# A change to a kernel

A Trainium2 kernel in raw Bass. Each change is traced through the code before it is run; then its result is given, and at the end why.

## The inputs

The reference program's inputs, by name, type and shape:

~~~text
x: float32 [8, 128, 128, 128]
L0_conv_Wq: float32 [128, 128]
L0_conv_bq: float32 [128]
L0_conv_Wk: float32 [128, 128]
L0_conv_bk: float32 [128]
L0_conv_Wv: float32 [128, 128]
L0_conv_bv: float32 [128]
L0_conv_W1: float32 [256, 128]
L0_conv_b1: float32 [256]
L0_conv_W2: float32 [128, 256]
L0_conv_b2: float32 [128]
L1_conv_w_conv1_pw: float32 [128, 128, 1, 1]
L1_conv_b_conv1_pw: float32 [128]
L1_conv_w_conv1_dw: float32 [128, 1, 3, 3]
L1_conv_b_conv1_dw: float32 [128]
L1_conv_w_conv2_g: float32 [16, 8, 3, 3]
L1_conv_b_conv2_g: float32 [16]
L1_conv_w_conv2_pw: float32 [16, 8, 1, 1]
L1_conv_b_conv2_pw: float32 [16]
L1_conv_w_conv211: float32 [16, 128, 1, 1]
L1_conv_b_conv211: float32 [16]
L1_conv_attgamma: float32 [1, 16, 1, 1]
L1_conv_ga1: float32 [1, 128, 1, 1]
L1_conv_selfb: float32 [1, 16, 128]
L1_conv_selfw: float32 [1, 16, 2304]
~~~

## The kernel

This version passes the check below. Parts that the changes do not touch are left out, as marked.

~~~python
from contextlib import ExitStack
import concourse.bass as bass
from concourse import mybir
FP32 = mybir.dt.float32
FP32R = mybir.dt.float32r
ALU = mybir.AluOpType
ACT = mybir.ActivationFunctionType
AXIS_X = mybir.AxisListType.X
C = 128
H = W = 128
GS = 8
WIN = GS * GS
HID = 256
BANK = 512
TILES_PER_IMAGE = H // GS
PAIRS = W // GS // 2
HALF = W // 2
ROWS = 16
BANDS_PER_IMAGE = H // ROWS
PAD = 2
WP = W + 2
XROWS = ROWS + 4
EROWS = ROWS + 2
CHUNK_ROWS = BANK // W
CHUNKS = ROWS // CHUNK_ROWS
PW_CHUNKS = XROWS // CHUNK_ROWS
TAPS = 9
NSET = 16
Q = CHUNKS * TAPS
PRODUCTS = 12
TAP_BUFFERS = 4
HALVES = ((0, 10), (10, 18))
VECTOR_MERGES = tuple(TAPS * j + t for j in range(CHUNKS) for t in (0, 2)) + (4, 22)
POOL_MERGES = tuple(TAPS * j + 6 for j in range(CHUNKS))
OPS = [op for q in range(Q) for op in [("product", q)] + [("merge", q - 2)] * (q - 2 in VECTOR_MERGES)]
OP_COUNT = {op: i + 1 for i, op in enumerate(OPS)}
PARTNERS = {q + 1 for q in VECTOR_MERGES + POOL_MERGES}
TERMS = [q for q in range(Q) if q not in PARTNERS]
VECTOR_TERMS = [q for q in TERMS if q not in POOL_MERGES]
TERM_SLOT = {q: q + (7 if q in POOL_MERGES else 3 if q in VECTOR_MERGES else 1) for q in TERMS}
FIRST_TERM = [min((TERM_SLOT[q], q) for q in TERMS if q // TAPS == j)[1] for j in range(CHUNKS)]
LAST_TERM = [max((TERM_SLOT[q], q) for q in TERMS if q // TAPS == j)[1] for j in range(CHUNKS)]
TERM_COUNT = {q: i + 1 for i, q in enumerate(sorted(VECTOR_TERMS, key=lambda q: (TERM_SLOT[q], q)))}
BACK_SLOTS = [TERM_SLOT[LAST_TERM[j]] + 2 for j in range(CHUNKS)]
ATT_HIGH, ATT_LOW = 23.2, 25
CONV_SLOTS = 18
COEFFICIENT_SLOT = 21
PW_SLOTS = [25, 27, 29, 31, 33]
def at_least(engine, semaphore, value):
    if isinstance(value, int) and value <= 0:
        return
    engine.wait_ge(semaphore, value)
def pipelined(engine, steps, parts, step):
    def peeled(s):
        step([s - k if 0 <= s - k < steps else None for k in range(parts)], s % 2)
    for s in range(4):
        peeled(s)
    with engine.Fori(2, steps // 2) as i:
        for s in range(2):
            step([i * 2 + (s - k) for k in range(parts)], s)
    for s in range(steps, steps + parts - 1):
        peeled(s)
def window_pair(image_rows, pair):
    return image_rows[:, :, 2 * GS * pair:2 * GS * (pair + 1)].rearrange("c h (w v) -> c w h v", w=2)
def score_window(slot, half):
    group, odd = divmod(slot, 2)
    return 4 * group + ((3, 1) if odd else (0, 2))[half]
def windows(in_window_order):
    return in_window_order.rearrange("c w (h v) -> c w h v", v=GS)
def mix_tokens(nc, x, x2, Wq, bq, Wk, bk, Wv, bv, W1, b1, W2, b2):
# ... lines 71 to 73 left out
    with ExitStack() as ctx:
        def sb(name, shape, dt=FP32):
            return ctx.enter_context(nc.sbuf_tensor(name, shape, dt))
        def bank(name, banks=1):
            return ctx.enter_context(nc.psum_tensor(name, [C, banks * BANK], FP32))
        def sem(name):
            return ctx.enter_context(nc.semaphore(name))
        raw = sb("raw", [C, 7, C])
        wT = sb("wT", [C, 7, C])
        ident = sb("ident", [C, C])
        bias_q, bias_k, bias_v, bias_2 = (sb(f"bias_{n}", [C, 1]) for n in "qkv2")
        bias_1 = sb("bias_1", [C, 2])
# ... lines 86 to 100 left out
        xo = [sb(f"xo{p}", [C, GS, W]) for p in range(2)]
        ring = [bank(f"ring{p}") for p in range(2)]
        ps_s = bank("ps_s")
        ps_ta = bank("ps_ta", 2)
        ps_w2 = bank("ps_w2", 2)
        loaded = sem("loaded")
        ident_zero, ident_ready = sem("ident_zero"), sem("ident_ready")
# ... lines 108 to 110 left out
        x_in = [sem(f"x_in{p}") for p in range(2)]
# ... lines 112 to 117 left out
        def input_count(m, p):
            return (m - p) // 2 * 16 + 16 if isinstance(m, int) else (m - p) * 8 + 16
        def half(t, h):
            return t[:, :, HALF * h:HALF * (h + 1)]
        def x_tile(n):
            first = (n % TILES_PER_IMAGE) * GS
            return x[bass.ds(n // TILES_PER_IMAGE, 1), :, bass.ds(first, GS), :].rearrange("b c h w -> (b c) h w")
        def x2_tile(n):
            first = (n % TILES_PER_IMAGE) * GS + PAD
            return x2[bass.ds(n // TILES_PER_IMAGE, 1), :, bass.ds(first, GS), :].rearrange("b c h w -> (b c) h w")
        with nc.Block() as block:
            @block.sync
            def _(sp):
# ... lines 131 to 134 left out
                for m in range(2):
                    sp.dma_start(bias_1[:, m:m + 1], b1[m * C:(m + 1) * C].rearrange("(c a) -> c a", a=1)).then_inc(loaded, 16)
                sp.dma_start(xt[0][:, :, :], x_tile(0)).then_inc(x_in[0], 16)
                sp.dma_start(xt[1][:, :, :], x_tile(1)).then_inc(x_in[1], 16)
                sp.wait_ge(zeros_ready, 1)
                for r in (0, H + PAD):
                    sp.dma_start(x2[:, :, r:r + PAD, :].rearrange("b c h w -> c b (h w)"), zero_rows[:, :, :]).then_inc(zeros_stored, 16)
                def load_and_store(n, p, uses, more=True):
                    if more:
                        sp.wait_ge(x1_ready, 2 * n + 2)
                        sp.dma_start(xt[p][:, :, :], x_tile(n + 2)).then_inc(x_in[p], 16)
                    sp.wait_ge(xo_ready, 2 * n + 2)
                    sp.dma_start(x2_tile(n), xo[p][:, :, :]).then_inc(stored[p], 16)
# ... lines 148 to 156 left out
            def _(pool):
                nc.gpsimd.memset(ident[:, :], 0.0).then_inc(ident_zero, 1)
                pool.wait_ge(ident_zero, 1)
                nc.gpsimd.affine_select(out=ident[:, :], in_=ident[:, :], compare_op=ALU.not_equal, fill=1.0, base=0,
                                        pattern=[[-1, C]], channel_multiplier=1).then_inc(ident_ready, 1)
                nc.gpsimd.memset(zero_rows[:, :, :], 0.0).then_inc(zeros_ready, 1)
                nc.gpsimd.memset(probsT[:, :, :], 0.0).then_inc(zeros_ready, 1)
            @block.tensor
            def _(pe):
                pe.wait_ge(loaded, 16 * 13)
                pe.wait_ge(ident_ready, 1)
                for i in range(7):
                    if i >= 2:
                        pe.wait_ge(wt_ready, i - 1)
                    nc.tensor.matmul(ring[i % 2][:, 0:C], raw[:, i, :], ident[:, :], is_transpose=True,
                                     start=True, stop=True).then_inc(wt_done, 1)
                pe.wait_ge(wt_ready, 7)
                def project(m, p, which):
                    if which == 0:
                        at_least(pe, x_in[p], input_count(m, p))
                    for h in range(2):
                        if which == 0 and isinstance(m, int) and m == 1:
                            pe.wait_ge(qkv_ready, 5 + h)
                        elif which == 0:
                            at_least(pe, gelu_ready, 4 * m - 5 + h)
                        else:
                            pe.wait_ge(qkv_ready, 6 * m + 1 + h)
                        nc.tensor.matmul(ring[h][:, :], wT[:, which, :], half(xt[p], h), start=True, stop=True).then_inc(qkv_done, 1)
                def values(m, p):
                    pe.wait_ge(xw_ready, m + 1)
                    for h in range(2):
                        pe.wait_ge(qkv_ready, 6 * m + 3 + h)
                        for j in range(PAIRS // 2):
                            mm = nc.tensor.matmul(ring[h][:, C * j:C * (j + 1)], xw[:, PAIRS * h + 2 * j:PAIRS * h + 2 * j + 2, :], wT[:, 2, :],
                                                  start=(j == 0), stop=(j == PAIRS // 2 - 1), skip_group_check=True)
                        mm.then_inc(qkv_done, 1)
                def window_scores(m):
                    pe.wait_ge(qkv_ready, 6 * m + 4)
                    at_least(pe, centred, m)
                    for a in range(2):
                        for j in range(PAIRS):
                            w = score_window(j, a)
                            mm = nc.tensor.matmul(ps_s[WIN * a:WIN * (a + 1), WIN * j:WIN * (j + 1)],
                                                  q_sb[:, w, :], k_sb[:, w, :],
                                                  start=(j == 0), stop=(j == PAIRS - 1), skip_group_check=True)
                    mm.then_inc(s_done, 1)
                def transpose_probs(n):
                    pe.wait_ge(probs_ready, n + 1)
                    at_least(pe, x1_ready, 2 * n - 1)
                    for g in range(PAIRS // 2):
                        mm = nc.tensor.matmul(ps_ta[:, C * g:C * (g + 1)], probs[:, 2 * g:2 * g + 2, :], ident[:, :],
                                              is_transpose=True, start=True, stop=True)
                    mm.then_inc(t_done, 1)
                def attend(n, p):
                    pe.wait_ge(probsT_ready, n + 1)
                    pe.wait_ge(qkv_ready, 6 * n + 6)
                    for h in range(2):
                        out = ps_ta[:, BANK * h:BANK * (h + 1)].rearrange("c (h w) -> c h w", h=GS)
                        for j in range(PAIRS // 2):
                            pair = h * PAIRS // 2 + j
                            mm = nc.tensor.matmul(window_pair(out, j), vT[p][:, pair, :], probsT[:, pair, :],
                                                  start=(j == 0), stop=(j == PAIRS // 2 - 1), skip_group_check=True)
                        mm.then_inc(av_done, 1)
                def mlp_up(n, front):
                    pe.wait_ge(x1_ready, 2 * n + 2)
                    for h in range(2):
                        for m in range(2):
# ... lines 224 to 229 left out
                            nc.tensor.matmul(ring[m][:, :], wT[:, 3 + m, :], x1[:, 4 * h:4 * h + 4, :],
                                             start=True, stop=True).then_inc(w1_done, 1)
                def mlp_down(n):
                    for h in range(2):
                        pe.wait_ge(gelu_ready, 4 * n + 2 + 2 * h)
                        at_least(pe, xo_ready, 2 * n - 1 + h)
                        for m in range(2):
                            mm = nc.tensor.matmul(ps_w2[:, BANK * h:BANK * (h + 1)], wT[:, 5 + m, :], hidden[:, h, m, :],
                                                  start=(m == 0), stop=(m == 1))
                        mm.then_inc(w2_done, 1)
                def step(items, p):
                    m, n = items
                    if m is not None:
                        project(m, p, 0)
                        project(m, p, 1)
                    if n is not None:
                        transpose_probs(n)
                    if m is not None:
                        values(m, p)
                    if n is not None:
                        attend(n, 1 - p)
                    if m is not None:
                        window_scores(m)
                    if n is not None:
                        mlp_up(n, m is not None)
                        mlp_down(n)
                pipelined(pe, tiles, 2, step)
            @block.scalar
            def _(act):
                act.wait_ge(loaded, 16 * 13)
                act.wait_ge(zeros_ready, 2)
                def step(items, p):
                    m, n = items
                    if m is not None:
                        at_least(act, s_done, m)
                        for i, (dst, bias) in enumerate(((q_sb, bias_q), (k_sb, bias_k))):
                            for h in range(2):
                                act.wait_ge(qkv_done, 6 * m + 2 * i + h + 1)
                                nc.scalar.activation(windows(dst[:, PAIRS * h:PAIRS * (h + 1), :]),
                                                     ring[h][:, :].rearrange("c (h w v) -> c w h v", h=GS, v=GS),
                                                     ACT.Identity, bias=bias[:, 0:1]).then_inc(qkv_ready, 1)
                    if n is not None:
                        act.wait_ge(t_done, n + 1)
                        at_least(act, av_done, 2 * n)
                        low = ps_ta[WIN:C, 0:BANK].rearrange("l (g b k) -> l g b k", b=2, k=WIN)
                        nc.scalar.activation(probsT[0:WIN, :, 0:WIN], ps_ta[0:WIN, 0:BANK].rearrange("l (j k) -> l j k", k=WIN), ACT.Copy)
                        for b in range(2):
                            a = nc.scalar.activation(probsT[WIN:C, b:PAIRS:2, WIN:C], low[:, :, 1 - b, :], ACT.Copy)
                        a.then_inc(probsT_ready, 1)
                    if m is not None:
                        for h in range(2):
                            act.wait_ge(qkv_done, 6 * m + 5 + h)
                            nc.scalar.activation(vT[p][:, 4 * h:4 * h + 4, :], ring[h][:, :].rearrange("c (h w) -> c h w", h=4),
                                                 ACT.Copy).then_inc(qkv_ready, 1)
                    if n is not None:
                        at_least(act, w2_done, 2 * n)
                        for h in range(2):
                            for i in range(2):
                                act.wait_ge(w1_done, 4 * n + 2 * h + i + 1)
                                nc.scalar.activation(hidden[:, h, i, :], ring[i][:, :], ACT.Gelu,
                                                     bias=bias_1[:, i:i + 1]).then_inc(gelu_ready, 1)
                    if m is not None:
                        act.wait_ge(centred, m + 1)
                        at_least(act, probs_ready, m)
                        nc.scalar.activation(expd[:, :, :], scores[:, :, :], ACT.Exp, scale=scale).then_inc(exp_done, 1)
                pipelined(act, tiles, 2, step)
            @block.vector
            def _(dve):
# ... lines 298 to 300 left out
                def stores_done(n, p):
                    if isinstance(n, int):
                        at_least(dve, stored[p], (n - p) // 2 * 16)
                    else:
                        dve.wait_ge(stored[p], (n - p) * 8)
                def step(items, p):
                    m, n = items
                    if m is not None:
                        dve.wait_ge(x_in[p], input_count(m, p))
                        at_least(dve, qkv_done, 6 * m)
                        nc.vector.tensor_copy(windows(xw[:, :, :]), xt[p][:, :, :].rearrange("c h (w v) -> c w h v", v=GS)).then_inc(xw_ready, 1)
                    if n is not None:
                        at_least(dve, w1_done, 4 * n)
                        at_least(dve, xo_ready, 2 * n)
                        for h in range(2):
                            dve.wait_ge(av_done, 2 * n + h + 1)
                            nc.vector.scalar_tensor_tensor(
                                out=half(x1, h), in0=ps_ta[:, BANK * h:BANK * (h + 1)].rearrange("c (h w) -> c h w", h=GS),
                                scalar=bias_v[:, 0:1], in1=half(xt[1 - p], h), op0=ALU.add, op1=ALU.add).then_inc(x1_ready, 1)
                    if m is not None:
                        s = ps_s[:, :].rearrange("k (j l) -> k j l", l=WIN)
                        dve.wait_ge(s_done, m + 1)
                        nc.vector.reduce_max(row_max[:, :], s, AXIS_X).then_inc(maxed, 1)
                        dve.wait_ge(maxed, m + 1)
                        at_least(dve, exp_done, m)
                        nc.vector.tensor_tensor(scores[:, :, :], s, row_max[:, :].unsqueeze(2).to_broadcast([C, PAIRS, WIN]),
                                                ALU.subtract).then_inc(centred, 1)
                    if n is not None:
                        stores_done(n, 1 - p)
                        for h in range(2):
                            dve.wait_ge(w2_done, 2 * n + h + 1)
                            nc.vector.scalar_tensor_tensor(
                                out=xo[1 - p][:, 4 * h:4 * h + 4, :], in0=ps_w2[:, BANK * h:BANK * (h + 1)].rearrange("c (h w) -> c h w", w=W),
                                scalar=bias_2[:, 0:1], in1=x1[:, 4 * h:4 * h + 4, :], op0=ALU.add, op1=ALU.add).then_inc(xo_ready, 1)
                    if m is not None:
                        dve.wait_ge(exp_done, m + 1)
                        nc.vector.reduce_sum(row_sum[:, :], expd[:, :, :], AXIS_X).then_inc(summed, 1)
                        dve.wait_ge(summed, m + 1)
                        nc.vector.reciprocal(row_inv[:, :], row_sum[:, :]).then_inc(inverted, 1)
                        dve.wait_ge(inverted, m + 1)
                        at_least(dve, t_done, m)
                        nc.vector.tensor_tensor(probs[:, :, :], expd[:, :, :], row_inv[:, :].unsqueeze(2).to_broadcast([C, PAIRS, WIN]),
                                                ALU.mult).then_inc(probs_ready, 1)
                pipelined(dve, tiles, 2, step)
def convolve(nc, x2, out, w_pw, b_pw, w_dw, b_dw, w_g, b_g, w_att, b_att, w_211, b_211, gamma, ga1, selfb, selfw):
    images = out.shape[0]
    bands = images * BANDS_PER_IMAGE
    SLOTS = 2 * TAPS + 1
    with ExitStack() as ctx:
        ctx.enter_context(nc.allow_non_contiguous_dma(reason="small transposed weights"))
        def sb(name, shape, dt=FP32):
            return ctx.enter_context(nc.sbuf_tensor(name, shape, dt))
        def bank(name, banks=1):
            return ctx.enter_context(nc.psum_tensor(name, [C, banks * BANK], FP32))
        def sem(name):
            return ctx.enter_context(nc.semaphore(name))
        ident = sb("ident2", [C, C])
        pw_raw = sb("pw_raw", [C, C])
        pwT = sb("pwT", [C, C])
        bias_pw, bias_dw = sb("bias_pw", [C, 1]), sb("bias_dw", [C, 1])
        dw = sb("dw", [C, TAPS])
# ... lines 362 to 371 left out
        ga_row = sb("ga_row", [C, C])
        basis = sb("basis", [C, SLOTS, C], FP32R)
        flag_top, flag_bottom = sb("flag_top", [C, bands]), sb("flag_bottom", [C, bands])
        bias_top, bias_bottom = sb("bias_top", [C, bands]), sb("bias_bottom", [C, bands])
        xin = [sb(f"xin{p}", [C, XROWS, WP]) for p in range(2)]
        e0 = [sb(f"e0_{p}", [C, XROWS, WP]) for p in range(2)]
        enh = [sb(f"enh{p}", [C, 2, EROWS, WP]) for p in range(2)]
        enh_x = sb("enh_x", [C, ROWS, W])
        tap_sb = [sb(f"tap{i}", [C, HALVES[0][1], W]) for i in range(TAP_BUFFERS)]
        h_sb = sb("h_sb", [C, BANK])
        h_up = sb("h_up", [C, BANK])
        h_prod = sb("h_prod", [C, BANK])
        att_hi = sb("att_hi", [C, BANK], FP32R)
        att_lo = sb("att_lo", [C, BANK], FP32R)
        att = [sb(f"att{p}", [C, CHUNKS, BANK], FP32R) for p in range(2)]
        products = sb("products", [C, PRODUCTS, 2, BANK])
        summedT = [sb(f"summedT{i}", [C, BANK]) for i in range(2)]
        out_sb = sb("out_sb", [C, ROWS, W])
        ps_k = [bank(f"ps_k{i}", 2) for i in range(2)]
        ps_t = [bank(f"ps_t{i}") for i in range(2)]
        ps_f = bank("ps_f")
        ps_m = bank("ps_m")
        loaded, zeroed, ident_ready = sem("loaded2"), sem("zeroed"), sem("ident_ready2")
        mask_step, setup_step, pwT_done, basis_ready = sem("mask_step"), sem("setup_step"), sem("pwT_done"), sem("basis_ready")
        flags_ready = sem("flags_ready")
        x_in = [sem(f"band_in{p}") for p in range(2)]
        pw_done, e0_ready = sem("pw_done"), sem("e0_ready")
        conv_done, h_ready, moved, h_prod_ready = sem("conv_done"), sem("h_ready"), sem("moved"), sem("h_prod_ready")
        att_done, att_hi_ready, att_lo_ready = sem("att_done"), sem("att_hi_ready"), sem("att_lo_ready")
        att_in = [sem(f"att_in{p}") for p in range(2)]
        tap_ready, dw_done, enh_ready, enh_x_ready = sem("tap_ready"), sem("dw_done"), sem("enh_ready"), sem("enh_x_ready")
        swapped = [[sem(f"swapped{p}_{h}") for h in range(2)] for p in range(2)]
        k_done, product_ready, term_done = sem("k_done"), sem("product_ready"), sem("term_done")
        pool_merged, pool_term_done = sem("pool_merged"), sem("pool_term_done")
        sum_done, sumT_ready, back_done, out_ready = sem("sum_done"), sem("sumT_ready"), sem("back_done"), sem("out_ready")
        stored = [sem(f"chunk_stored{j}") for j in range(CHUNKS)]
        LOADS = 7 + CHUNKS * 5 + CHUNKS + 4 * 2
        ring_memory = products[:, :, :, :].rearrange("c a s n -> c (a s n)")
        sw_raw = ring_memory[:, 0:2 * TAPS * C]
        basis_full = ring_memory[:, 2 * TAPS * C:2 * TAPS * C + SLOTS * C].rearrange("c (s n) -> c s n", n=C)
        def rounds(n, p, each):
            return (n - p) // 2 * each if isinstance(n, int) else (n - p) * (each // 2)
        def x_band(n):
            return x2[bass.ds(n // BANDS_PER_IMAGE, 1), :, bass.ds((n % BANDS_PER_IMAGE) * ROWS, XROWS), :].rearrange("b c h w -> (b c) h w")
        def out_chunk(n, j):
            first = (n % BANDS_PER_IMAGE) * ROWS + CHUNK_ROWS * j
            return out[bass.ds(n // BANDS_PER_IMAGE, 1), :, bass.ds(first, CHUNK_ROWS), :].rearrange("b c h w -> (b c) h w")
        with nc.Block() as block:
            @block.sync
            def _(sp):
                sp.wait_ge(zeroed, 1)
                count = [0]
                def load(dst, src):
                    sp.dma_start(dst, src).then_inc(loaded, 16)
                    count[0] += 1
                def column(v):
                    return v.rearrange("(c a) -> c a", a=1)
# ... lines 429 to 448 left out
                def swap_channels(m, p, h):
                    sp.wait_ge(enh_ready, 2 * m + h + 1)
                    lo, hi = HALVES[h]
                    for i in range(2):
                        sp.dma_start(enh[p][i:C:2, 1, lo:hi, :], enh[p][1 - i:C:2, 0, lo:hi, :]).then_inc(swapped[p][h], 16)
                def loads(m, p):
                    at_least(sp, enh_x_ready, m - 1)
                    sp.dma_start(xin[p][:, :, 1:W + 1], x_band(m)).then_inc(x_in[p], 16)
                def attention_rows(m, p):
                    sp.wait_ge(att_hi_ready, m + 1)
                    for block_row, src in ((0, att_hi), (1, att_hi), (2, att_lo), (3, att_lo)):
                        if block_row == 2:
                            sp.wait_ge(att_lo_ready, m + 1)
                        for j in range(CHUNKS):
                            sp.dma_start(att[p][32 * block_row:32 * block_row + NSET, j, :].bitcast(FP32),
                                         src[32 * j:32 * j + NSET, :].bitcast(FP32)).then_inc(att_in[p], 16)
                def store(n, j):
                    sp.wait_ge(out_ready, CHUNKS * n + j + 1)
                    sp.dma_start(out_chunk(n, j), out_sb[:, CHUNK_ROWS * j:CHUNK_ROWS * (j + 1), :]).then_inc(stored[j], 16)
                def step(items, p):
                    l, m, n, o = items
                    b = 1 - p
                    if n is not None:
                        swap_channels(n, p, 1)
                    if o is not None:
                        store(o, CHUNKS - 1)
                    if l is not None:
                        loads(l, p)
                    if n is not None:
                        store(n, 0)
                    if m is not None:
                        swap_channels(m, b, 0)
                        attention_rows(m, b)
                    if n is not None:
                        store(n, 1)
                        store(n, 2)
# ... lines 485 to 488 left out
            def _(pool):
# ... lines 490 to 500 left out
                nc.gpsimd.memset(g_mask[:, :], 1.0)
                nc.gpsimd.memset(ident[:, :], 0.0).then_inc(zeroed, 1)
                pool.wait_ge(zeroed, 1)
                nc.gpsimd.affine_select(out=ident[:, :], in_=ident[:, :], compare_op=ALU.not_equal, fill=1.0, base=0,
                                        pattern=[[-1, C]], channel_multiplier=1).then_inc(ident_ready, 1)
                nc.gpsimd.affine_select(out=g_mask[:, :], in_=g_mask[:, :], compare_op=ALU.is_ge, fill=0.0, base=0,
# ... lines 507 to 515 left out
                def add_tap(m, p, h, t):
                    lo, hi = HALVES[h]
                    add = (TAPS - 1) * h + t - 1
                    pool.wait_ge(tap_ready, 2 * TAPS * m + TAPS * h + t + 1)
                    at_least(pool, dw_done, 2 * (TAPS - 1) * m + add)
                    own = enh[p][:, 0, lo:hi, 1:W + 1]
                    nc.gpsimd.tensor_tensor(own, own, tap_sb[add % TAP_BUFFERS][:, 0:hi - lo, :], ALU.add).then_inc(dw_done, 1)
                def add_input(n, p):
                    pool.wait_ge(dw_done, 2 * (TAPS - 1) * (n + 1))
                    at_least(pool, sum_done, CHUNKS * n)
                    nc.gpsimd.tensor_tensor(enh_x[:, :, :], enh[p][:, 0, 1:ROWS + 1, 1:W + 1],
                                            xin[p][:, 2:ROWS + 2, 1:W + 1], ALU.add).then_inc(enh_x_ready, 1)
                def merge(n, index):
                    q = POOL_MERGES[index]
                    pool.wait_ge(product_ready, len(OPS) * n + OP_COUNT["product", q + 1])
                    lead = products[:, q % PRODUCTS, :, :]
                    nc.gpsimd.tensor_tensor(lead, lead, products[:, (q + 1) % PRODUCTS, :, :], ALU.add).then_inc(pool_merged, 1)
                def step(items, p):
                    l, m, n, o = items
                    b = 1 - p
                    def taps(h, first, last):
                        if m is not None:
                            for t in range(first, last):
                                add_tap(m, b, h, t)
                    if o is not None:
                        merge(o, 3)
                    taps(0, 1, 3)
                    if n is not None:
                        add_input(n, p)
                        merge(n, 0)
                    taps(0, 3, 7)
                    if n is not None:
                        merge(n, 1)
                    taps(0, 7, TAPS)
                    taps(1, 1, 4)
                    if n is not None:
                        merge(n, 2)
                    taps(1, 4, TAPS)
                pipelined(pool, bands, 4, step)
            @block.tensor
            def _(pe):
                pe.wait_ge(loaded, 16 * (LOADS))
                pe.wait_ge(ident_ready, 1)
                nc.tensor.matmul(ps_m[:, 0:C], pw_raw[:, :], ident[:, :], is_transpose=True, start=True, stop=True).then_inc(pwT_done, 1)
                pe.wait_ge(basis_ready, 1)
                def pointwise(m, p, c):
                    if c == 0:
                        pe.wait_ge(x_in[p], rounds(m, p, 16) + 16)
                        at_least(pe, att_lo_ready, m)
                    else:
                        pe.wait_ge(e0_ready, PW_CHUNKS * m + c)
                    nc.tensor.matmul(ps_m[:, :], pwT[:, :], xin[p][:, CHUNK_ROWS * c:CHUNK_ROWS * (c + 1), 1:W + 1],
                                     start=True, stop=True).then_inc(pw_done, 1)
                def group_taps(m, p, first, last):
                    for i in range(first, last):
                        t, j = divmod(i, CHUNKS)
                        if i == 0:
                            pe.wait_ge(e0_ready, PW_CHUNKS * m + PW_CHUNKS)
                        dy, dx = divmod(t, 3)
                        r = 1 + CHUNK_ROWS * j + dy
                        mm = nc.tensor.matmul(ps_m[32 * j:32 * j + 32, :], gT[:, t, :], xin[p][:, r:r + CHUNK_ROWS, dx:dx + W],
                                              start=(t == 0), stop=(t == TAPS - 1))
                        if i == TAPS * CHUNKS - 1:
                            mm.then_inc(conv_done, 1)
                def coefficients(m):
                    pe.wait_ge(h_prod_ready, m + 1)
                    nc.tensor.matmul(ps_m[:, :], attA[:, :, :], h_prod[:, :], start=True, stop=False)
                    nc.tensor.matmul(ps_m[:, :], attB[:, :, :], h_sb[:, :], start=False, stop=True).then_inc(att_done, 1)
                def basis_kernels(n, p, q):
                    j, t = divmod(q, TAPS)
                    if q >= 2:
                        pe.wait_ge(product_ready, len(OPS) * n + OP_COUNT["product", q - 2])
                    else:
                        at_least(pe, product_ready, len(OPS) * (n - 1) + OP_COUNT["product", q + Q - 2])
                    for s in range(2):
                        mm = nc.tensor.matmul(ps_k[q % 2][:, BANK * s:BANK * (s + 1)], basis[:, 2 * t + s, :], att[p][:, j, :],
                                              start=True, stop=True)
                    mm.then_inc(k_done, 1)
                def add_term(n, q):
                    j = q // TAPS
                    if q in POOL_MERGES:
                        pe.wait_ge(pool_merged, len(POOL_MERGES) * n + POOL_MERGES.index(q) + 1)
                    else:
                        kind = "merge" if q in VECTOR_MERGES else "product"
                        pe.wait_ge(product_ready, len(OPS) * n + OP_COUNT[kind, q])
                    if q == FIRST_TERM[j]:
                        at_least(pe, sumT_ready, CHUNKS * n + j - 1)
                    for s in range(2):
                        for r in range(CHUNK_ROWS):
                            mm = nc.tensor.matmul(ps_t[j % 2][:, C * r:C * (r + 1)], products[:, q % PRODUCTS, s, C * r:C * (r + 1)],
                                                  ident[:, :], is_transpose=True, start=(q == FIRST_TERM[j] and s == 0 and r == 0),
                                                  stop=False, skip_group_check=True)
                    mm.then_inc(pool_term_done if q in POOL_MERGES else term_done, 1)
                    if q == LAST_TERM[j]:
                        if j == 0:
                            pe.wait_ge(enh_x_ready, n + 1)
                        for r in range(CHUNK_ROWS):
                            mm = nc.tensor.matmul(ps_t[j % 2][:, C * r:C * (r + 1)], enh_x[:, CHUNK_ROWS * j + r, :], ident[:, :],
                                                  is_transpose=True, start=False, stop=(r == CHUNK_ROWS - 1), skip_group_check=True)
                        mm.then_inc(sum_done, 1)
                def back(n, p, j):
                    at_least(pe, out_ready, CHUNKS * n + j)
                    nc.tensor.matmul(ps_f[:, :], basis[:, SLOTS - 1, :], att[p][:, j, :], start=True, stop=False, skip_group_check=True)
                    pe.wait_ge(sumT_ready, CHUNKS * n + j + 1)
                    for r in range(CHUNK_ROWS):
                        mm = nc.tensor.matmul(ps_f[:, C * r:C * (r + 1)], summedT[j % 2][:, C * r:C * (r + 1)], ident[:, :],
                                              is_transpose=True, start=False, stop=(r == CHUNK_ROWS - 1), skip_group_check=True)
                    mm.then_inc(back_done, 1)
                def step(items, p):
                    l, m, n, o = items
                    b = 1 - p
                    for q in range(Q):
                        if n is not None and q + 2 < Q:
                            basis_kernels(n, p, q + 2)
                        elif m is not None and q + 2 >= Q:
                            if q + 2 == Q:
                                pe.wait_ge(att_in[b], rounds(m, b, 256) + 256)
                            basis_kernels(m, b, q + 2 - Q)
                        for band, parity, slot in ((o, b, q + Q), (n, p, q)):
                            if band is not None:
                                for at in sorted(TERMS, key=lambda at: (TERM_SLOT[at], at)):
                                    if TERM_SLOT[at] == slot:
                                        add_term(band, at)
                                if slot in BACK_SLOTS:
                                    back(band, parity, BACK_SLOTS.index(slot))
                        if m is not None:
                            if q < CONV_SLOTS:
                                group_taps(m, b, 2 * q, 2 * q + 2)
                            if q == COEFFICIENT_SLOT:
                                coefficients(m)
                        if l is not None and q in PW_SLOTS:
                            pointwise(l, p, PW_SLOTS.index(q))
                pipelined(pe, bands, 4, step)
            @block.scalar
            def _(act):
                act.wait_ge(flags_ready, 1)
                def e0_rows(m, p, c):
                    act.wait_ge(pw_done, PW_CHUNKS * m + c + 1)
                    if c == 0:
                        at_least(act, tap_ready, 2 * TAPS * (m - 1))
                    ps = ps_m[:, :].rearrange("c (h w) -> c h w", w=W)
                    pieces = [(0, 4, bias_pw[:, 0:1])]
                    if c == 0:
                        pieces = [(0, 2, bias_top[:, bass.ds(m, 1)]), (2, 4, bias_pw[:, 0:1])]
                    if c == PW_CHUNKS - 1:
                        pieces = [(0, 2, bias_pw[:, 0:1]), (2, 4, bias_bottom[:, bass.ds(m, 1)])]
                    for lo, hi, bias in pieces:
                        a = nc.scalar.activation(e0[p][:, CHUNK_ROWS * c + lo:CHUNK_ROWS * c + hi, 1:W + 1], ps[:, lo:hi, :],
                                                 ACT.Identity, bias=bias)
                    a.then_inc(e0_ready, 1)
                def h_rows(m):
                    act.wait_ge(conv_done, m + 1)
                    nc.scalar.activation(h_sb[:, :], ps_m[:, :], ACT.Identity, bias=bias_h[:, 0:1]).then_inc(h_ready, 1)
                def att_high(m, p):
                    act.wait_ge(att_done, m + 1)
                    if isinstance(m, int) and m == 0:
                        pass
                    else:
                        act.wait_ge(att_in[1 - p], rounds(m - 1, 1 - p, 256) + 256)
                    nc.scalar.activation(att_hi[:, :], ps_m[:, :], ACT.Identity, bias=bias_att[:, 0:1]).then_inc(att_hi_ready, 1)
                def clear_outside(m, p, h):
                    act.wait_ge(dw_done, (TAPS - 1) * (2 * m + h + 1))
                    row, flag = ((0, flag_top), (EROWS - 1, flag_bottom))[h]
                    nc.scalar.activation(enh[p][:, 0, row, 1:W + 1], enh[p][:, 0, row, 1:W + 1], ACT.Copy,
                                         scale=flag[:, bass.ds(m, 1)]).then_inc(enh_ready, 1)
                def sum_out(n, j):
                    act.wait_ge(sum_done, CHUNKS * n + j + 1)
                    at_least(act, back_done, CHUNKS * n + j - 1)
                    nc.scalar.activation(summedT[j % 2][:, :], ps_t[j % 2][:, :], ACT.Copy).then_inc(sumT_ready, 1)
                def chunk_out(n, j):
                    act.wait_ge(back_done, CHUNKS * n + j + 1)
                    at_least(act, stored[j], 16 * n)
                    nc.scalar.activation(out_sb[:, CHUNK_ROWS * j:CHUNK_ROWS * (j + 1), :],
                                         ps_f[:, :].rearrange("c (h w) -> c h w", w=W), ACT.Copy).then_inc(out_ready, 1)
                def tap_product(m, p, h, t):
                    dy, dx = divmod(t, 3)
                    lo, hi = HALVES[h]
                    src = e0[p][:, lo + dy:hi + dy, dx:dx + W]
                    if t == 0:
                        if h == 0:
                            act.wait_ge(e0_ready, PW_CHUNKS * m + PW_CHUNKS)
                            at_least(act, enh_x_ready, m - 1)
                            for swap in swapped[p]:
                                at_least(act, swap, rounds(m, p, 32))
                            at_least(act, product_ready, len(OPS) * (m - 1))
                        nc.scalar.activation(enh[p][:, 0, lo:hi, 1:W + 1], src, ACT.Identity, bias=bias_dw[:, 0:1],
                                             scale=dw[:, 0:1]).then_inc(tap_ready, 1)
                    else:
                        add = (TAPS - 1) * h + t - 1
                        at_least(act, dw_done, 2 * (TAPS - 1) * m + add + 1 - TAP_BUFFERS)
                        nc.scalar.activation(tap_sb[add % TAP_BUFFERS][:, 0:hi - lo, :], src, ACT.Copy, scale=dw[:, t:t + 1]).then_inc(tap_ready, 1)
                TIMES = ([(at, tap_product, 1, (0, t)) for t, at in enumerate((0, 0.1, 2, 3, 10, 12, 13.5, 15, 17))] +
                         [(at, tap_product, 1, (1, t)) for t, at in enumerate((19.5, 20, 21.5, 23, 25, 27.5, 29, 30.5, 32))] +
                         [(TERM_SLOT[LAST_TERM[j]] + 1, sum_out, 2, (j,)) for j in range(CHUNKS)] +
                         [(BACK_SLOTS[j] + 1, chunk_out, 2, (j,)) for j in range(CHUNKS)] +
                         [(at + 1, e0_rows, 0, (c,)) for c, at in enumerate(PW_SLOTS)] +
                         [(CONV_SLOTS + 0.5, h_rows, 1, ()), (ATT_HIGH, att_high, 1, ()),
                          (22, clear_outside, 1, (0,)), (Q + 1, clear_outside, 1, (1,))])
                def step(items, p):
                    for at, action, part, args in sorted(TIMES, key=lambda entry: entry[0] % Q):
                        k = part + (at >= Q)
                        if items[k] is not None:
                            if action in (sum_out, chunk_out, h_rows):
                                action(items[k], *args)
                            else:
                                action(items[k], (p + k) % 2, *args)
                pipelined(act, bands, 4, step)
            @block.vector
            def _(dve):
# ... lines 725 to 734 left out
                for t in range(TAPS):
                    for i in range(2):
                        for s in range(2):
                            col = 2 * TAPS * i + TAPS * (i ^ s) + t
                            nc.vector.tensor_tensor(basis_full[:, 2 * t + s, :].rearrange("n (g i) -> n g i", i=2)[:, :, i:i + 1],
                                                    by_group[:, :, col:col + 1], ga[:, :, i:i + 1], ALU.mult)
                nc.vector.tensor_tensor(basis_full[:, SLOTS - 1, :], sb_raw[:, :], ga_row[:, :], ALU.mult).then_inc(setup_step, 1)
                dve.wait_ge(setup_step, 1)
                nc.vector.tensor_copy(basis[:, :, :], basis_full[:, :, :]).then_inc(setup_step, 1)
                dve.wait_ge(setup_step, 2)
                for r in (32, 96):
                    nc.vector.tensor_tensor(basis[r:r + 32, :, :], basis_full[r:r + 32, :, :], basis[r:r + 32, :, :].bitcast(FP32),
                                            ALU.subtract)
                dve.wait_ge(pwT_done, 1)
                nc.vector.tensor_copy(pwT[:, :], ps_m[:, 0:C]).then_inc(basis_ready, 1)
                def buffer_free(n, q):
                    before, at = (n, q - PRODUCTS) if q >= PRODUCTS else (n - 1, q - PRODUCTS + Q)
                    if at in POOL_MERGES:
                        at_least(dve, pool_term_done, len(POOL_MERGES) * before + POOL_MERGES.index(at) + 1)
                    elif at in VECTOR_TERMS:
                        at_least(dve, term_done, len(VECTOR_TERMS) * before + TERM_COUNT[at])
                    elif at - 1 in POOL_MERGES:
                        at_least(dve, pool_merged, len(POOL_MERGES) * before + POOL_MERGES.index(at - 1) + 1)
                    else:
                        at_least(dve, product_ready, len(OPS) * before + OP_COUNT["merge", at - 1])
                def product(n, p, q):
                    j, t = divmod(q, TAPS)
                    dy, dx = divmod(t, 3)
                    r = CHUNK_ROWS * j + dy
                    dve.wait_ge(k_done, Q * n + q + 1)
                    buffer_free(n, q)
                    nc.vector.tensor_tensor(products[:, q % PRODUCTS, :, :].rearrange("c s (h w) -> c s h w", w=W),
                                            ps_k[q % 2][:, :].rearrange("c (s h w) -> c s h w", s=2, w=W),
                                            enh[p][:, :, r:r + CHUNK_ROWS, dx:dx + W], ALU.mult).then_inc(product_ready, 1)
                def merge(n, q):
                    dve.wait_ge(product_ready, len(OPS) * n + OP_COUNT["product", q + 1])
                    lead = products[:, q % PRODUCTS, :, :]
                    nc.vector.tensor_tensor(lead, lead, products[:, (q + 1) % PRODUCTS, :, :], ALU.add).then_inc(product_ready, 1)
                def step(items, p):
                    l, m, n, o = items
                    for q in range(Q):
                        if m is not None and q == 19:
                            dve.wait_ge(h_ready, m + 1)
                        if n is not None:
                            if q in (0, 2 * TAPS):
                                dve.wait_ge(swapped[p][q > 0], rounds(n, p, 32) + 32)
                            product(n, p, q)
                            if ("merge", q - 2) in OPS:
                                merge(n, q - 2)
                        if m is not None:
                            if q == 19:
                                nc.vector.stream_shuffle(h_up[:, :], h_sb[:, :],
                                                         [(i + NSET // 2) % 32 for i in range(32)]).then_inc(moved, 1)
                            if q == 20:
                                dve.wait_ge(moved, m + 1)
                                nc.vector.tensor_tensor(h_prod[:, :], h_sb[:, :], h_up[:, :], ALU.mult).then_inc(h_prod_ready, 1)
                            if q == ATT_LOW:
                                dve.wait_ge(att_hi_ready, m + 1)
                                nc.vector.scalar_tensor_tensor(out=att_lo[:, :], in0=ps_m[:, :], scalar=bias_att[:, 0:1],
                                                               in1=att_hi[:, :].bitcast(FP32), op0=ALU.add,
                                                               op1=ALU.subtract).then_inc(att_lo_ready, 1)
                pipelined(dve, bands, 4, step)
def build(nc, x, Wq, bq, Wk, bk, Wv, bv, W1, b1, W2, b2, w_pw, b_pw, w_dw, b_dw, w_g, b_g, w_att, b_att,
          w_211, b_211, gamma, ga1, selfb, selfw, out):
    scratch = nc.dram_tensor("layer0_out", (x.shape[0], C, H + 2 * PAD, W), FP32, kind="Internal").ap()
    mix_tokens(nc, x, scratch, Wq, bq, Wk, bk, Wv, bv, W1, b1, W2, b2)
    convolve(nc, scratch, out, w_pw, b_pw, w_dw, b_dw, w_g, b_g, w_att, b_att, w_211, b_211, gamma, ga1, selfb, selfw)
_INPUTS = ["x", "L0_conv_Wq", "L0_conv_bq", "L0_conv_Wk", "L0_conv_bk", "L0_conv_Wv", "L0_conv_bv", "L0_conv_W1",
# ... lines 803 to 805 left out
def kernel(**inputs):
    import numpy as np
    import concourse.bacc as bacc
    from concourse.bass_utils import run_bass_kernel_spmd
    nc = bacc.Bacc("TRN2", target_bir_lowering=False, num_devices=1)
    arrays, args = {}, []
    for name in _INPUTS:
        a = np.ascontiguousarray(inputs[name])
        arrays[f"in_{name}"] = a
        args.append(nc.dram_tensor(f"in_{name}", a.shape, mybir.dt.from_np(a.dtype), kind="ExternalInput").ap())
    out = nc.dram_tensor("out", inputs["x"].shape, FP32, kind="ExternalOutput").ap()
# ... lines 817 to 820 left out
~~~

## The check

Each version is built for the chip and then run in the instruction-level simulator with its race detector on. The run must end, and the outputs must be finite and agree with the reference within bounds. A version can fail by a data race, a semaphore race, a deadlock, NaN or inf, wrong values, a read of memory that it has not written, or a refusal by the build. The simulator fills memory that was never written with NaN and refuses most reads of bytes that still belong to an earlier tile. The race detector takes semaphore waits and drains, with what follows from them, as order. Queue order serves between TensorE's matmuls and transposes, except in the row-tile case below; on another engine it does not order a compute instruction's write after an earlier compute instruction's read, whatever the distance. It also counts as data races, when nothing orders them, two engines on one PSUM bank and 32-partition quadrant, reads included; two matmuls from different row tiles of one tiling mode into one bank and quadrant; and two Pool instructions in which different Q7 cores both read or both write the same 16 partitions, the cores being counted from each operand's start partition. A wait on an engine's compute instruction covers its earlier compute instructions. Most reads of SBUF or PSUM bytes last written under another tensor's name are refused, padding included.

## Change 1, to the kernel above

~~~diff
--- before.py
+++ after.py
@@ -30,22 +30,23 @@
 PRODUCTS = 12
 TAP_BUFFERS = 4
 HALVES = ((0, 10), (10, 18))
-VECTOR_MERGES = tuple(TAPS * j + t for j in range(CHUNKS) for t in (0, 2)) + (4, 22)
-POOL_MERGES = tuple(TAPS * j + 6 for j in range(CHUNKS))
+VECTOR_MERGES = (0, 2, 9, 11, 18, 20, 27, 29, 4, 22)
+POOL_MERGES = (6, 15, 24, 33)
 OPS = [op for q in range(Q) for op in [("product", q)] + [("merge", q - 2)] * (q - 2 in VECTOR_MERGES)]
 OP_COUNT = {op: i + 1 for i, op in enumerate(OPS)}
 PARTNERS = {q + 1 for q in VECTOR_MERGES + POOL_MERGES}
 TERMS = [q for q in range(Q) if q not in PARTNERS]
 VECTOR_TERMS = [q for q in TERMS if q not in POOL_MERGES]
-TERM_SLOT = {q: q + (7 if q in POOL_MERGES else 3 if q in VECTOR_MERGES else 1) for q in TERMS}
+TERM_SLOT = dict(zip(TERMS, (4, 7, 10, 13, 10, 12, 15, 17, 19, 23, 19, 21, 24, 27, 31, 28, 30, 33, 34, 37, 41, 39)))
 FIRST_TERM = [min((TERM_SLOT[q], q) for q in TERMS if q // TAPS == j)[1] for j in range(CHUNKS)]
 LAST_TERM = [max((TERM_SLOT[q], q) for q in TERMS if q // TAPS == j)[1] for j in range(CHUNKS)]
 TERM_COUNT = {q: i + 1 for i, q in enumerate(sorted(VECTOR_TERMS, key=lambda q: (TERM_SLOT[q], q)))}
-BACK_SLOTS = [TERM_SLOT[LAST_TERM[j]] + 2 for j in range(CHUNKS)]
-ATT_HIGH, ATT_LOW = 23.2, 25
-CONV_SLOTS = 18
-COEFFICIENT_SLOT = 21
-PW_SLOTS = [25, 27, 29, 31, 33]
+BACK_SLOTS = [18, 25, 37, 45]
+SHUFFLE_SLOT = 19
+ATT_HIGH, ATT_LOW = 23.3, 25
+CONV_SLOTS = [28, 28, 30, 30, 36, 37, 38, 39, 39, 41, 42, 44, 46, 47, 48, 48, 50, 54]
+COEFFICIENT_SLOT = 22
+PW_SLOTS = [19, 20, 24, 29, 35]
 def at_least(engine, semaphore, value):
     if isinstance(value, int) and value <= 0:
         return
@@ -389,7 +390,7 @@
         out_sb = sb("out_sb", [C, ROWS, W])
         ps_k = [bank(f"ps_k{i}", 2) for i in range(2)]
         ps_t = [bank(f"ps_t{i}") for i in range(2)]
-        ps_f = bank("ps_f")
+        ps_p = bank("ps_p")
         ps_m = bank("ps_m")
         loaded, zeroed, ident_ready = sem("loaded2"), sem("zeroed"), sem("ident_ready2")
         mask_step, setup_step, pwT_done, basis_ready = sem("mask_step"), sem("setup_step"), sem("pwT_done"), sem("basis_ready")
@@ -561,16 +562,15 @@
                 def pointwise(m, p, c):
                     if c == 0:
                         pe.wait_ge(x_in[p], rounds(m, p, 16) + 16)
-                        at_least(pe, att_lo_ready, m)
-                    else:
-                        pe.wait_ge(e0_ready, PW_CHUNKS * m + c)
-                    nc.tensor.matmul(ps_m[:, :], pwT[:, :], xin[p][:, CHUNK_ROWS * c:CHUNK_ROWS * (c + 1), 1:W + 1],
+                    at_least(pe, e0_ready, PW_CHUNKS * m + c)
+                    nc.tensor.matmul(ps_p[:, :], pwT[:, :], xin[p][:, CHUNK_ROWS * c:CHUNK_ROWS * (c + 1), 1:W + 1],
                                      start=True, stop=True).then_inc(pw_done, 1)
                 def group_taps(m, p, first, last):
                     for i in range(first, last):
                         t, j = divmod(i, CHUNKS)
                         if i == 0:
-                            pe.wait_ge(e0_ready, PW_CHUNKS * m + PW_CHUNKS)
+                            pe.wait_ge(x_in[p], rounds(m, p, 16) + 16)
+                            at_least(pe, att_lo_ready, m)
                         dy, dx = divmod(t, 3)
                         r = 1 + CHUNK_ROWS * j + dy
                         mm = nc.tensor.matmul(ps_m[32 * j:32 * j + 32, :], gT[:, t, :], xin[p][:, r:r + CHUNK_ROWS, dx:dx + W],
@@ -599,7 +599,7 @@
                         kind = "merge" if q in VECTOR_MERGES else "product"
                         pe.wait_ge(product_ready, len(OPS) * n + OP_COUNT[kind, q])
                     if q == FIRST_TERM[j]:
-                        at_least(pe, sumT_ready, CHUNKS * n + j - 1)
+                        at_least(pe, out_ready, CHUNKS * n + j - 1)
                     for s in range(2):
                         for r in range(CHUNK_ROWS):
                             mm = nc.tensor.matmul(ps_t[j % 2][:, C * r:C * (r + 1)], products[:, q % PRODUCTS, s, C * r:C * (r + 1)],
@@ -614,11 +614,10 @@
                                                   is_transpose=True, start=False, stop=(r == CHUNK_ROWS - 1), skip_group_check=True)
                         mm.then_inc(sum_done, 1)
                 def back(n, p, j):
-                    at_least(pe, out_ready, CHUNKS * n + j)
-                    nc.tensor.matmul(ps_f[:, :], basis[:, SLOTS - 1, :], att[p][:, j, :], start=True, stop=False, skip_group_check=True)
                     pe.wait_ge(sumT_ready, CHUNKS * n + j + 1)
+                    nc.tensor.matmul(ps_t[j % 2][:, :], basis[:, SLOTS - 1, :], att[p][:, j, :], start=True, stop=False, skip_group_check=True)
                     for r in range(CHUNK_ROWS):
-                        mm = nc.tensor.matmul(ps_f[:, C * r:C * (r + 1)], summedT[j % 2][:, C * r:C * (r + 1)], ident[:, :],
+                        mm = nc.tensor.matmul(ps_t[j % 2][:, C * r:C * (r + 1)], summedT[j % 2][:, C * r:C * (r + 1)], ident[:, :],
                                               is_transpose=True, start=False, stop=(r == CHUNK_ROWS - 1), skip_group_check=True)
                     mm.then_inc(back_done, 1)
                 def step(items, p):
@@ -638,11 +637,12 @@
                                         add_term(band, at)
                                 if slot in BACK_SLOTS:
                                     back(band, parity, BACK_SLOTS.index(slot))
-                        if m is not None:
-                            if q < CONV_SLOTS:
-                                group_taps(m, b, 2 * q, 2 * q + 2)
-                            if q == COEFFICIENT_SLOT:
-                                coefficients(m)
+                        for band, parity, slot in ((l, p, q), (m, b, q + Q)):
+                            for k, at in enumerate(CONV_SLOTS):
+                                if band is not None and at == slot:
+                                    group_taps(band, parity, 2 * k, 2 * k + 2)
+                        if m is not None and q == COEFFICIENT_SLOT:
+                            coefficients(m)
                         if l is not None and q in PW_SLOTS:
                             pointwise(l, p, PW_SLOTS.index(q))
                 pipelined(pe, bands, 4, step)
@@ -653,7 +653,7 @@
                     act.wait_ge(pw_done, PW_CHUNKS * m + c + 1)
                     if c == 0:
                         at_least(act, tap_ready, 2 * TAPS * (m - 1))
-                    ps = ps_m[:, :].rearrange("c (h w) -> c h w", w=W)
+                    ps = ps_p[:, :].rearrange("c (h w) -> c h w", w=W)
                     pieces = [(0, 4, bias_pw[:, 0:1])]
                     if c == 0:
                         pieces = [(0, 2, bias_top[:, bass.ds(m, 1)]), (2, 4, bias_pw[:, 0:1])]
@@ -686,7 +686,7 @@
                     act.wait_ge(back_done, CHUNKS * n + j + 1)
                     at_least(act, stored[j], 16 * n)
                     nc.scalar.activation(out_sb[:, CHUNK_ROWS * j:CHUNK_ROWS * (j + 1), :],
-                                         ps_f[:, :].rearrange("c (h w) -> c h w", w=W), ACT.Copy).then_inc(out_ready, 1)
+                                         ps_t[j % 2][:, :].rearrange("c (h w) -> c h w", w=W), ACT.Copy).then_inc(out_ready, 1)
                 def tap_product(m, p, h, t):
                     dy, dx = divmod(t, 3)
                     lo, hi = HALVES[h]
@@ -709,7 +709,7 @@
                          [(TERM_SLOT[LAST_TERM[j]] + 1, sum_out, 2, (j,)) for j in range(CHUNKS)] +
                          [(BACK_SLOTS[j] + 1, chunk_out, 2, (j,)) for j in range(CHUNKS)] +
                          [(at + 1, e0_rows, 0, (c,)) for c, at in enumerate(PW_SLOTS)] +
-                         [(CONV_SLOTS + 0.5, h_rows, 1, ()), (ATT_HIGH, att_high, 1, ()),
+                         [(CONV_SLOTS[-1] - Q + 0.5, h_rows, 1, ()), (ATT_HIGH, att_high, 1, ()),
                           (22, clear_outside, 1, (0,)), (Q + 1, clear_outside, 1, (1,))])
                 def step(items, p):
                     for at, action, part, args in sorted(TIMES, key=lambda entry: entry[0] % Q):
@@ -773,7 +773,7 @@
                 def step(items, p):
                     l, m, n, o = items
                     for q in range(Q):
-                        if m is not None and q == 19:
+                        if m is not None and q == SHUFFLE_SLOT:
                             dve.wait_ge(h_ready, m + 1)
                         if n is not None:
                             if q in (0, 2 * TAPS):
@@ -782,10 +782,10 @@
                             if ("merge", q - 2) in OPS:
                                 merge(n, q - 2)
                         if m is not None:
-                            if q == 19:
+                            if q == SHUFFLE_SLOT:
                                 nc.vector.stream_shuffle(h_up[:, :], h_sb[:, :],
                                                          [(i + NSET // 2) % 32 for i in range(32)]).then_inc(moved, 1)
-                            if q == 20:
+                            if q == SHUFFLE_SLOT + 1:
                                 dve.wait_ge(moved, m + 1)
                                 nc.vector.tensor_tensor(h_prod[:, :], h_sb[:, :], h_up[:, :], ALU.mult).then_inc(h_prod_ready, 1)
                             if q == ATT_LOW:
~~~

### Trace

1. The hunks in order.
   - Constants: `VECTOR_MERGES` and `POOL_MERGES` become literals, `TERM_SLOT` a table and `BACK_SLOTS` fixed. `SHUFFLE_SLOT` is new, `CONV_SLOTS` becomes a list of 18, the coefficient slot is 22, and `PW_SLOTS = [19, 20, 24, 29, 35]`.
   - PSUM: `ps_f` is replaced by `ps_p`.
   - PE `pointwise`: writes `ps_p`, and waits on `e0_ready` for every c.
   - PE `group_taps`: waits on `x_in` and `att_lo_ready` at i == 0.
   - PE `add_term`: the first term waits on `out_ready`.
   - PE `back`: writes `ps_t[j % 2]`; its `out_ready` wait goes.
   - PE `step`: conv is placed by slots of bands l and m.
   - ACT: `e0_rows` reads `ps_p`, `chunk_out` reads `ps_t`, and the `h_rows` time changes.
   - DVE: 19 and 20 are written as `SHUFFLE_SLOT` and `SHUFFLE_SLOT + 1`.

2. Merge constants. With TAPS = 9 and CHUNKS = 4, the old expression gives 0, 2, 9, 11, 18, 20, 27, 29, then 4, 22; pool gives 6, 15, 24, 33. The literals are the same. The partners are 1, 3, 5, 7, 10, 12, 16, 19, 21, 23, 25, 28, 30, 34, which leaves 22 TERMS: 0, 2, 4, 6, 8, 9, 11, 13, 14, 15, 17, 18, 20, 22, 24, 26, 27, 29, 31, 32, 33, 35. The zip table has 22 entries, so no term is lost.

3. Term order. Slots are 0:4, 2:7, 4:10, 6:13, 8:10; 9:12, 11:15, 13:17, 14:19, 15:23, 17:19; 18:21, 20:24, 22:27, 24:31, 26:28; 27:30, 29:33, 31:34, 32:37, 33:41, 35:39. The last terms are 6, 15, 24, 33 at 13, 23, 31, 41; the first are 0, 9, 18, 27 at 4, 12, 21, 30. Each first term precedes the others of its chunk, so its `start` opens the bank's group.

4. Does `back` on `ps_t` collide with ACT or with the next chunk? `back` waits `sumT_ready, CHUNKS * n + j + 1`, so `sum_out` j has finished reading the bank. `start=True` clears the written bits and the transposes follow, the same sequence that `ps_f` had. `chunk_out` reads after `back_done`. The next user of the bank is chunk j + 2, whose first term waits out_ready 4n + (j + 2) - 1 = 4n + j + 1, exactly chunk j's output. For j = 0 of band n + 1 the wait is 4n + 3, chunk 2's output. These orders hold.

5. Can those waits be met in PE order? `back` 0 at 18 precedes term 18 at 21, and `back` 1 at 25 precedes 27 at 30. `back` 2 at 37 precedes the next band's first term at 36 + 4 = 40, and `back` 3 at 45 precedes 36 + 12 = 48. No cycle on PE alone.

6. `ps_m` and `ps_p`. The PSUM sum is 4 + 2 + 1 + 1 = 8 banks of 2 KiB, as before. Conv starts at slot 28 in the step where the band is l; att_lo of the preceding band is at DVE slot 25, and `at_least(pe, att_lo_ready, m)` orders PE after that reader. Conv ends at 54, which is q = 18 of the next step, before `h_rows` at 18.5, the shuffle at 19, coefficients at 22, att_high at 23.3 and att_low at 25. For `ps_p`, `e0_ready >= 5m + c` places each pointwise matmul after the preceding ACT read. The zero margins of xin and the preparation of `gT` lie in lines left out; they are not judged.

7. ACT placement of `e0_rows`. The entry is `(at + 1, e0_rows, 0, (c,))`, giving 20, 21, 25, 30 and 36. Q is 36, so the last entry meets `k = part + (at >= Q)` with k = 0 + 1 = 1, and it runs in the following step on `items[1]`. Its parity is `(p + 1) % 2`. For band 0 this is step 1, where p = 1 gives parity 0, so the buffer is right. Before the change the last was 34 and stayed within the step.

8. Where in that following step does it run? The key is `entry[0] % Q`, which is 36 % 36 = 0. The entry `(0, tap_product, 1, (0, 0))` also has key 0 % 36 = 0. No other entry does: the wrapped ones are sum_out 42 to 6, chunk_out 38 and 46 to 2 and 10, and clear_outside 37 to 1. Python's `sorted` is stable, so a tie keeps list order. `TIMES` begins with the tap_product list, while the `e0_rows` list comes fourth. So `tap_product(m, p, 0, 0)` is issued on ACT ahead of `e0_rows(m, p, 4)`, both for the same band m.

9. What does that tap_product wait for? With t == 0 and h == 0: `act.wait_ge(e0_ready, PW_CHUNKS * m + PW_CHUNKS)`. PW_CHUNKS = 20 // 4 = 5. In the printed code only `a.then_inc(e0_ready, 1)` in `e0_rows` raises it, once per call.

10. First trips, by hand. Step 0 has l = 0. ACT runs e0_rows c = 0, 1, 2, 3 at keys 20, 21, 25, 30; the c = 4 entry asks items[1], which is None, and is skipped. e0_ready = 4. PE at q = 35 waits e0_ready >= 4, issues pointwise c = 4 and raises pw_done to 5. Step 1 has l = 1, m = 0. ACT's first entry is tap_product(0, 0, 0, 0), which waits e0_ready >= 5. The fifth increment belongs to e0_rows(0, 0, 4), next on the same ACT instruction stream, behind the wait. The value stays at 4.

11. Could another path free it? PE in step 1 goes on to pointwise(1, 1, 0) at q = 19, whose wait is e0_ready >= 5, so PE stops too. Pool waits tap_ready >= 2, which never comes, and DVE has no band-0 products without progress from the others. Nothing else printed increments `e0_ready`; if a hidden setup line did, the old `PW_CHUNKS * m + c` waits would have been one short of their purpose. The steady trip would have the same order (band m = i * 2 + s - 1), but it is never reached.

12. Weighing. The `ps_t` sharing, the riskiest-looking edit, is closed by the `out_ready` wait in `add_term`. The margin and `gT` ordering before the new early conv is only a possible race on lines not shown. The ACT order is fixed by printed constants on every schedule: the wait for the fifth e0 chunk stands ahead of the instruction that produces it. The forecast is a deadlock at the start of the second convolve step, for band 0.

Verdict before the run: it deadlocks (chance of passing: 3 in 100).

### Result

The version deadlocked.

~~~text
DeadlockException: Deadlock detected!
simulate(): machine quiescent with 41 timeline(s) still parked — deadlock:
  core 0 I-1222: parked on SemWait { wait: SyncWait { sync_type: semaphore, id: 152, ant_name: Some("enh_ready"), wait_mode: sem_ge_imm, wait_value: Some(1), wait_reg: None }, receive_overhead_ns: 0 }
  core 0 I-1626: parked on SemWait { wait: SyncWait { sync_type: semaphore, id: 150, ant_name: Some("tap_ready"), wait_mode: sem_ge_imm, wait_value: Some(2), wait_reg: None }, receive_overhead_ns: 35 }
  core 0 I-2205: parked on SemWait { wait: SyncWait { sync_type: semaphore, id: 140, ant_name: Some("e0_ready"), wait_mode: sem_ge_imm, wait_value: Some(5), wait_reg: None }, receive_overhead_ns: 29 }
  core 0 I-4858: parked on SemWait { wait: SyncWait { sync_type: semaphore, id: 140, ant_name: Some("e0_ready"), wait_mode: sem_ge_imm, wait_value: Some(5), wait_reg: None }, receive_overhead_ns: 8 }
[cut]
~~~

## Trying a fix

Steps 8 to 10 found it: the two `e0_ready` waits for 5 fit `tap_product` and `pointwise`; `tap_ready` 2 and `enh_ready` 1 follow. The list is cut. The repair can put the wrapped fifth `e0_rows` first; moving the tap's tied key keeps `PW_SLOTS`.

~~~diff
--- before.py
+++ after.py
@@ -705,5 +705,5 @@
                         at_least(act, dw_done, 2 * (TAPS - 1) * m + add + 1 - TAP_BUFFERS)
                         nc.scalar.activation(tap_sb[add % TAP_BUFFERS][:, 0:hi - lo, :], src, ACT.Copy, scale=dw[:, t:t + 1]).then_inc(tap_ready, 1)
-                TIMES = ([(at, tap_product, 1, (0, t)) for t, at in enumerate((0, 0.1, 2, 3, 10, 12, 13.5, 15, 17))] +
+                TIMES = ([(at, tap_product, 1, (0, t)) for t, at in enumerate((0.05, 0.1, 2, 3, 10, 12, 13.5, 15, 17))] +
                          [(at, tap_product, 1, (1, t)) for t, at in enumerate((19.5, 20, 21.5, 23, 25, 27.5, 29, 30.5, 32))] +
                          [(TERM_SLOT[LAST_TERM[j]] + 1, sum_out, 2, (j,)) for j in range(CHUNKS)] +
~~~

Key 0 now holds only `e0_rows` for c = 4, so the fifth increment precedes the tap at 0.05, still ahead of 0.1. It waits only for PE's pointwise at q = 35. The remaining risk is a fault hidden until now in the early conv or shared `ps_t`. The `out_ready` waits at slots 4, 12, 21 and 30 follow ACT outputs at 2, 10, 19 and 26, and pointwise waits order conv after ACT's `flags_ready` wait, so a pass is likely. Chance of passing: 88 in 100.

The patched version passed the check.

The run confirms the cure: with the tap keyed 0.05, the fifth `e0_rows` precedes it in the same step, and the check met no fault in the early conv or the shared `ps_t`; the patched version was not run on a chip. Nothing of the change is given up, and no wait is added, since that tap already needed the fifth increment. Ending `PW_SLOTS` in 34 would be another place (not run), but it would alter the change's table.

## Why change 1 failed

The deciding rule comes from the code: a wait must not precede, on one engine, an instruction without which its count cannot be reached. The Trainium skill's TensorE page calls ScalarE strict FIFO, so a chip would hang too (not run).

Before the change, `PW_SLOTS` ended in 33, so the last `e0_rows` ran at 34, inside its own step and ahead of the next step's first tap. List order in `TIMES` did not matter between these two, because no `e0_rows` entry wrapped.

The trace in hindsight. Steps 7 to 10 decided it. Two details are wrong, neither of them deciding: step 1 says that the `h_rows` time changes, but `CONV_SLOTS[-1] - Q + 0.5` is 18.5, as `CONV_SLOTS + 0.5` was, and step 8 calls the `e0_rows` list fourth, which counts the two tap lists as one. Step 6 left the early conv's xin margins and `gT` open as lines left out. Step 12 kept them only as a possible race. The try's appeal to `flags_ready` rests on lines left out too, since the instruction that raises it is not printed. The patched version starts conv at the same slot 28, and the check met no race there, which settles the doubt for the simulator only. Step 11's remark on a hidden setup increment was a guess, and the waits parked at 5 bear out that none made up the count.

To carry over. When slot numbers feed a schedule that wraps modulo the step length, recompute each shifted key, including ties under stable sorting. Check that every producer is still issued before the same engine's wait for it.
